# A change to a kernel

A Trainium2 kernel in Tile. Each change is traced through the code before it is run; then its result is given, and at the end why.

## The inputs

The reference program's inputs, by name, type and shape:

~~~text
x: float32 [3125, 256]
src: int32 [103125]
dst: int32 [103125]
L0_gnn_W_rel: float32 [256, 512]
L0_gnn_b_rel: float32 [512]
L0_gnn_W_root: float32 [256, 512]
L0_gnn_W_ih: float32 [2048, 512]
L0_gnn_W_hh: float32 [2048, 512]
L0_gnn_b_ih: float32 [2048]
L0_gnn_b_hh: float32 [2048]
L0_gnn_W_fc: float32 [512, 256]
L0_gnn_b_fc: float32 [256]
L0_mix_kln_weight: float32 [8, 1, 32]
L0_mix_kln_bias: float32 [8, 1, 32]
L0_mix_vln_weight: float32 [8, 1, 32]
L0_mix_vln_bias: float32 [8, 1, 32]
L0_ffn_Wr: float32 [256, 8]
L0_ffn_br: float32 [8]
L0_ffn_ln_g: float32 [8, 256]
L0_ffn_ln_b: float32 [8, 256]
L0_ffn_W1: float32 [8, 256, 1024]
L0_ffn_b1: float32 [8, 1024]
L0_ffn_W2: float32 [8, 1024, 256]
L0_ffn_b2: float32 [8, 256]
~~~

## The kernel

This version passes the check below. Parts that the changes do not touch are left out, as marked.

~~~python
from contextlib import ExitStack
import concourse.bass as bass
import concourse.tile as tile
from concourse import mybir
from concourse.bass import ds
from concourse.masks import make_identity
from concourse._compat import with_exitstack
F32 = mybir.dt.float32
I32 = mybir.dt.int32
BF16 = mybir.dt.bfloat16
F32R = mybir.dt.float32r
AF = mybir.ActivationFunctionType
OP = mybir.AluOpType
AX = mybir.AxisListType
N = 3125
C = 256
P = 126
T = 25
LAST = N - (T - 1) * P
NP = T * P
TQ = 4
KC = C // 128
HEADS = 8
HC = C // HEADS
DH = 512
KH = DH // 128
NE = 8
HID = 1024
KF = HID // 128
LN_EPS = 1e-5
MIX_EPS = 1e-5
D = 6
NG = NP // D
GQ = 5
GP = NG // GQ
SB = 256
NX = N // SB + 1
NBLK = 2 * N // SB + NE
SURE = 2 * N // SB + NE // 2
R = -(-N // SB) * SB
ROW = C + NE + 1
XROWS = NE * R + SB
KS = 2 * KC + KF
G = 8
GE = 256
GH = GE // 128
DT = D * T
BANK = 3
AC = 252
TB = 5
FAR = 1 << 20
MAGIC = 12582912.0
NONE = 3e38
@with_exitstack
def gps_layer(
    ctx: ExitStack,
    tc: tile.TileContext,
    n_edges: int,
    x, src, dst,
    W_rel, b_rel, W_root, W_ihT, b_ih, b_hh, W_fc, b_fc,
    kln_w, kln_b, vln_w, vln_b,
    Wr, br, ln_g, ln_b, W1, b1, W2, b2,
    out,
):
    nc = tc.nc
    NCP = src.shape[1]
    ROWS = -(-(NP + 128) // 128) * 128
    const = ctx.enter_context(tc.tile_pool(name="const", bufs=1))
    main = ctx.enter_context(tc.tile_pool(name="main", bufs=1))
    gw = ctx.enter_context(tc.tile_pool(name="gw", bufs=1))
    stat = ctx.enter_context(tc.tile_pool(name="stat", bufs=4))
    psum = ctx.enter_context(tc.tile_pool(name="psum", bufs=1, space=bass.MemoryType.PSUM))
    dram = ctx.enter_context(tc.tile_pool(name="dram", bufs=1, space=bass.MemoryType.DRAM))
    def ps_tr():
        return psum.tile([128, 512], F32, tag="tr", name="ps_tr", bufs=2)
    def ps_mm():
        return psum.tile([128, 512], F32, tag="mm", name="ps_mm", bufs=3)
    def ps_o():
        return psum.tile([128, 512], F32, tag="o", name="ps_o", bufs=3)
    def rows_of(vec, n, parts):
        return bass.AP(tensor=vec.tensor, offset=vec.offset, ap=[[0, parts], [1, n]])
    xn_dram = dram.tile([NP, C], F32, name="xn_dram")
    xT_dram = dram.tile([128, KC, NP], F32, name="xT_dram")
    root_dram = dram.tile([128, KH, NP], F32, name="root_dram")
    agg_dram = dram.tile([ROWS, C], F32, name="agg_dram")
    xs_dram = dram.tile([XROWS, ROW], F32, name="xs_dram")
    acc_dram = dram.tile([N + 128, C], F32, name="acc_dram")
    ends_dram = dram.tile([NCP + GH, 128, 2], F32, name="ends_dram")
    def tiles_of(ap, t0, t1):
        return ap[t0 * P:t1 * P, :].rearrange("(t p) c -> p t c", p=P)
    def load_nodes(to, t0, t1):
        if t1 == T:
            nc.vector.memset(to[:, T - 1 - t0, :], 0.0)
            nc.sync.dma_start(to[:LAST, T - 1 - t0, :], x[(T - 1) * P:N, :])
            t1 = T - 1
        if t1 > t0:
            nc.sync.dma_start(to[:, :t1 - t0, :], tiles_of(x, t0, t1))
    aggT = main.tile([128, KC, NP], F32, name="aggT")
    edges = ExitStack()
    ep = edges.enter_context(tc.tile_pool(name="edges", bufs=1))
    rowT = ep.tile([128, NG, GH], BF16, name="rowT")
    keyT = ep.tile([128, NG, GH], BF16, name="keyT")
    hi = ep.tile([P, T, C], F32R, name="hi")
    lo = ep.tile([P, T, C], F32R, name="lo")
    two = ep.tile([128, 1, DT, GH], BF16, name="two")
    jp = edges.enter_context(tc.tile_pool(name="adj", bufs=2))
    A0 = jp.tile([P, T, AC], F32R, name="A0", bufs=1)
    nodes = ExitStack()
    np_ = nodes.enter_context(tc.tile_pool(name="nodes", bufs=1))
    xn = np_.tile([P, T, C], F32, name="xn")
    found = ExitStack()
    sp = found.enter_context(tc.tile_pool(name="find", bufs=1, side="right"))
    raw = sp.tile([128, 2, NCP], I32, name="raw")
    firsts = sp.tile([GP, NCP], I32, name="firsts")
    behind = sp.tile([128, NCP], I32, name="behind")
    nc.vector.memset(behind[96:, :], FAR)
    wroot = gw.tile([128, KC, DH], F32, name="wroot")
    nc.sync.dma_start(raw[:, 0, :], dst)
    nc.sync.dma_start(raw[:, 1, :], src)
    nc.sync.dma_start(firsts, dst[0:1, :].to_broadcast([GP, NCP]))
    for b in range(T // TB):
        load_nodes(xn[:, b * TB:(b + 1) * TB, :], b * TB, (b + 1) * TB)
        if b == 1:
            nc.sync.dma_start(wroot, W_root.rearrange("(k p) m -> p k m", p=128))
    nc.sync.dma_start(behind[:112, :], dst[1:113, :])
    nc.sync.dma_start(behind[111:127, :], dst[112:, :])
    nc.sync.dma_start(behind[127:, :NCP - 1], dst[0:1, 1:])
    ident = const.tile([128, 128], F32, name="ident")
    make_identity(nc, ident)
    cols = const.tile([128, 128], F32, name="cols")
    nc.gpsimd.iota(cols, pattern=[[1, 128]], base=0, channel_multiplier=0,
                   allow_small_or_imprecise_dtypes=True)
    part = const.tile([128, 1], F32, name="part")
    nc.gpsimd.iota(part, pattern=[[0, 1]], base=0, channel_multiplier=1,
                   allow_small_or_imprecise_dtypes=True)
    limit = sp.tile([GP, GQ], F32, name="limit")
    nc.gpsimd.iota(limit, pattern=[[D * GP, GQ]], base=0, channel_multiplier=D,
                   allow_small_or_imprecise_dtypes=True)
    ones = const.tile([128, 128], F32, name="ones")
    nc.vector.memset(ones, 1.0)
    eps = const.tile([128, 1], F32, name="eps")
    nc.vector.memset(eps, LN_EPS)
    two_f = sp.tile([128, DT], F32, name="two_f")
    nc.gpsimd.iota(two_f, pattern=[[1, DT]], base=0, channel_multiplier=0,
                   allow_small_or_imprecise_dtypes=True)
    def moments(srcs):
        n = len(srcs)
        mv = stat.tile([P, TB, 2], F32, name="mv")
        for i, ap in enumerate(srcs):
            st = stat.tile([P, 6], F32, name="bn")
            nc.vector.bn_stats(st, ap)
            nc.vector.bn_aggr(mv[:, i, :], st)
        rs = stat.tile([P, TB], F32, name="rs")
        nc.scalar.activation(rs[:, :n], mv[:, :n, 1], AF.Sqrt, bias=eps[:P])
        nc.vector.reciprocal(rs[:, :n], rs[:, :n])
        return mv, rs
    def layernorm(dst_ap, src_ap):
        mv, rs = moments([src_ap])
        nc.vector.tensor_scalar(dst_ap, src_ap, mv[:, 0, 0:1], rs[:, 0:1],
                                op0=OP.subtract, op1=OP.mult)
    def transposed(dst_ap, srcs):
        pt = ps_tr()
        for i, s in enumerate(srcs):
            nc.tensor.transpose(pt[:, i * P:(i + 1) * P], s, ident[:P, :P])
        nc.vector.tensor_copy(dst_ap, pt[:, :len(srcs) * P])
    kvbd = const.tile([128, KC, 128], F32, name="kvbd")
    def columns_of(ap, k, name):
        of = gw.tile([128, k], F32, name=name)
        nc.sync.dma_start(of, ap)
        return of
    brel = columns_of(b_rel, KH, "brel")
    wcol = gw.tile([128, 2, KC], F32, name="wcol")
    for i, ap in enumerate((kln_w, kln_b)):
        nc.sync.dma_start(wcol[:, i, :], ap.rearrange("(k p) -> p k", p=128))
    wrow = gw.tile([128, 2, KC, 128], F32, name="wrow")
    for i, ap in enumerate((vln_w, vln_b)):
        nc.sync.dma_start(wrow[:, i].rearrange("p k c -> p (k c)"), rows_of(ap, C, 128))
    bfc = gw.tile([P, 1, C], F32, name="bfc")
    nc.sync.dma_start(bfc[:, 0, :], rows_of(b_fc, C, P))
    bg = columns_of(b_ih, 4 * KH, "bg").rearrange("p (g k) -> p g k", g=4)
    bg2 = columns_of(b_hh, 4 * KH, "bg2").rearrange("p (g k) -> p g k", g=4)
    wr = gw.tile([128, KC, NE], F32, name="wr")
    nc.sync.dma_start(wr, Wr.rearrange("(k p) e -> p k e", p=128))
    brb = gw.tile([P, 1, NE], F32, name="brb")
    nc.sync.dma_start(brb[:, 0, :], rows_of(br, NE, P))
    small = gw.tile([128, KS, NE], F32, name="small")
    ofs = [columns_of(ap, NE * k, f"of{k}{i}")
           for i, (ap, k) in enumerate(((ln_g, KC), (ln_b, KC), (b1, KF)))]
    total_i = const.tile([128, 1], I32, name="total_i")
    def find():
        rows = sp.tile([128, NCP // 128 + 1, 128, 2], F32, name="rows", tag="both")
        nr = -(-NCP // 128)
        nf, left = NCP // 128, NCP % 128
        nc.gpsimd.memset(rows[:, nf, :, 0], float(FAR))
        nc.gpsimd.memset(rows[:, nf, :, 1], 0.0)
        for i in range(2):
            ends = sp.tile([128, NCP], F32, name="ends", tag="ends", bufs=2)
            nc.vector.tensor_copy(ends, raw[:, i, :])
            for r in range(0, nr, 4):
                pt = ps_tr()
                m = min(4, nr - r)
                for j in range(m):
                    w = min(128, NCP - 128 * (r + j))
                    nc.tensor.transpose(pt[:w, 128 * j:128 * j + 128],
                                        ends[:, 128 * (r + j):128 * (r + j) + w], ident)
                whole_ = m if NCP >= 128 * (r + m) else m - 1
                if whole_:
                    nc.scalar.copy(rows[:, r:r + whole_, :, i],
                                   pt[:, :whole_ * 128].rearrange("p (r e) -> p r e", e=128))
                if whole_ < m:
                    nc.scalar.copy(rows[:left, r + whole_, :, i],
                                   pt[:left, whole_ * 128:m * 128])
        nc.scalar.dma_start(ends_dram[:nf * 128, :, :].rearrange("(r p) e o -> p r e o", p=128),
                            rows[:, :nf, :, :])
        pins.append(nc.scalar.dma_start(ends_dram[nf * 128:, :, :], rows[:left + GH, nf, :, :]))
        below = sp.tile([GP, GQ], F32, name="below")
        scr = sp.tile([GP, NCP], F32, name="scr", tag="ends", bufs=2)
        for q in range(GQ):
            nc.vector.tensor_scalar(scr, firsts, limit[:, q:q + 1], None, op0=OP.is_lt, op1=OP.add,
                                    accum_out=below[:, q:q + 1])
        at = sp.tile([GP, GQ], F32, name="at")
        nc.vector.tensor_scalar(at, below, -1.0, 0.0, op0=OP.add, op1=OP.max)
        at_i = sp.tile([GP, GQ], I32, name="at_i")
        pins.append(nc.vector.tensor_copy(at_i, at))
        near = sp.tile([GP, GQ, 128, 2], F32, name="near", tag="near")
        for q in range(GQ):
# ... lines 227 to 234 left out
        begin_i = sp.tile([GP, GQ], I32, name="begin_i")
        nc.vector.scalar_tensor_tensor(begin_i, at, 128.0, below, op0=OP.mult, op1=OP.add)
        both = sp.tile([GP, GQ, GE, 2], F32, name="both", tag="both")
# ... lines 238 to 244 left out
        st_ = sp.tile([GP, GQ, GE], F32, name="st_", tag="near")
        full = sp.tile([128, GQ], F32, name="full")
# ... lines 247 to 259 left out
        wrong = const.tile([128, 2], F32, name="wrong")
        order = sp.tile([128, NCP], F32, name="order", tag="ends", bufs=2)
# ... lines 262 to 266 left out
        total_f = const.tile([128, 1], F32, name="total_f")
        nc.vector.tensor_reduce(total_f, pw[:, :2], AX.X, OP.add)
        off = const.tile([128, 1], F32, name="off")
        nc.vector.tensor_scalar(off, total_f, 1.0, float(FAR), op0=OP.min, op1=OP.mult)
        nc.vector.tensor_copy(total_i, total_f)
        for q in range(GQ):
            pt = ps_tr()
            for o, of in enumerate((g_src, key)):
                for h in range(GH):
                    nc.tensor.transpose(pt[:, (o * GH + h) * GP:(o * GH + h + 1) * GP],
                                        of[:, q, h * 128:h * 128 + 128], ident[:GP, :GP])
            nc.scalar.copy(rowT[:, q * GP:(q + 1) * GP, :],
                           pt[:, :GH * GP].rearrange("p (h g) -> p g h", h=GH))
            nc.vector.tensor_scalar(keyT[:, q * GP:(q + 1) * GP, :],
                                    pt[:, GH * GP:2 * GH * GP].rearrange("p (h g) -> p g h", h=GH),
                                    off, None, op0=OP.add)
    def norm(b):
        s = slice(TB * b, TB * b + TB)
        mv, rs = moments([xn[:, t, :] for t in range(s.start, s.stop)])
        for i, t in enumerate(range(s.start, s.stop)):
            nc.vector.tensor_scalar(xn[:, t, :], xn[:, t, :], mv[:, i, 0:1], rs[:, i:i + 1],
                                    op0=OP.subtract, op1=OP.mult)
        nc.scalar.copy(hi[:, s, :], xn[:, s, :])
        nc.sync.dma_start(tiles_of(xn_dram, s.start, s.stop), xn[:, s, :])
    def root(t0):
        ts = range(t0, min(T, t0 + TQ))
        n = len(ts) * P
        xt = np_.tile([128, KC, TQ * P], F32, name="xt", bufs=2)
        for k in range(KC):
            pt = ps_tr()
            for i, t in enumerate(ts):
                nc.tensor.transpose(pt[:, i * P:(i + 1) * P], xn[:, t, 128 * k:128 * k + 128],
                                    ident[:P, :P])
            nc.scalar.copy(xt[:, k, :n], pt[:, :n])
        nc.sync.dma_start(xT_dram[:, :, t0 * P:t0 * P + n], xt[:, :, :n])
        for m in range(KH):
            pm = ps_mm()
            for k in range(KC):
                nc.tensor.matmul(pm[:, :n], wroot[:, k, 128 * m:128 * m + 128], xt[:, k, :n],
                                 start=(k == 0), stop=(k == KC - 1))
            hr = np_.tile([128, TQ * P], F32, name="hr", bufs=6)
            nc.scalar.activation(hr[:, :n], pm[:, :n], AF.Identity, bias=brel[:, m:m + 1])
            nc.sync.dma_start(root_dram[:, m, t0 * P:t0 * P + n], hr[:, :n])
    def build(A, g, c0, m):
        hr = jp.tile([128, BANK, P, GH], BF16, name="hr")
        hk = jp.tile([128, BANK, DT, GH], BF16, name="hk")
        for to, of, w in ((hr, rowT, P), (hk, keyT, DT)):
            row = nc.vector.tensor_tensor(
                to[:, :m], two[:, :, :w, :].to_broadcast([128, m, w, GH]),
                of[:, g:g + m, None, :].to_broadcast([128, m, w, GH]), OP.is_equal)
        pa = ps_mm()
        for i in range(m):
            for h in range(GH):
                mm = nc.tensor.matmul(pa[:P, i * DT:(i + 1) * DT], hr[:, i, :, h], hk[:, i, :, h],
                                      start=(h == 0), stop=(h == GH - 1))
        copy = nc.scalar.copy(A[:, :, c0:c0 + m * D],
                              pa[:P, :m * DT].rearrange("p (d t) -> p t d", t=T))
        return mm, row, copy
    cuts = [*range(0, NP, AC), NP]
    chunks = list(zip(cuts, cuts[1:]))
    def builds(A, c):
        d0, d1 = chunks[c]
        for d in range(d0, d1, BANK * D):
            yield build(A, d // D, d - d0, min(BANK, (d1 - d) // D))
    pins = []
    steps = find()
    next(steps)
    with ExitStack() as queued:
        for ins in pins:
            queued.enter_context(tc.issue_after(ins.ins))
        norm(0)
    root(0)
    norm(1)
    next(steps)
    nc.vector.tensor_copy(two[:, 0], two_f[:, :, None].to_broadcast([128, DT, GH]))
    root(TQ)
    norm(2)
    root(2 * TQ)
    for _ in steps:
        pass
    norm(3)
    root(3 * TQ)
    norm(4)
    found.close()
    for b in range(T // TB):
        u = slice(b * TB, b * TB + TB)
        nc.vector.tensor_tensor(lo[:, u, :], xn[:, u, :], hi[:, u, :], OP.subtract)
    parts = builds(A0, 0)
    for t0 in range(4 * TQ, T, TQ):
        root(t0)
        for _ in range(5):
            next(parts, None)
    nodes.close()
    gl = ctx.enter_context(tc.tile_pool(name="gl", bufs=1, side="right"))
    wrel = gl.tile([128, KC, DH], F32, name="wrel")
    nc.sync.dma_start(wrel, W_rel.rearrange("(k p) m -> p k m", p=128))
    wih = gl.tile([128, KH, 3, DH], F32, name="wih")
# ... lines 364 to 366 left out
    wfc = gl.tile([128, KH, C], F32, name="wfc")
    nc.sync.dma_start(wfc, W_fc.rearrange("(k p) m -> p k m", p=128))
    keep = ctx.enter_context(tc.tile_pool(name="keep", bufs=1, side="right"))
    nc.gpsimd.tensor_tensor(bg, bg, bg2, OP.add)
    o = 0
    for of in ofs:
# ... lines 373 to 375 left out
    tri = keep.tile([P, P], BF16, name="tri")
    nc.gpsimd.tensor_scalar(tri, cols[:P, :P], part[:P], None, op0=OP.is_gt)
    onesb = keep.tile([P, 128], BF16, name="onesb")
    nc.gpsimd.memset(onesb, 1.0)
    first = keep.tile([128, 1, NE], F32, name="first")
    nc.gpsimd.tensor_scalar(first[:, 0, :], cols[:, :NE], float(R), None, op0=OP.mult)
    token = keep.tile([P, T], I32, name="token")
    nc.gpsimd.iota(token, pattern=[[P, T]], base=0, channel_multiplier=1)
    valid = keep.tile([P, 1], F32, name="valid")
    nc.gpsimd.tensor_scalar(valid, part[:P], float(LAST), None, op0=OP.is_lt)
    seen = keep.tile([P, NE], BF16, name="seen")
    nc.gpsimd.memset(seen, 0.0)
    heads = keep.tile([128, 128], F32, name="heads")
    nc.gpsimd.memset(heads, 0.0)
    for i in range(128 // HC):
        nc.gpsimd.memset(heads[i * HC:(i + 1) * HC, i * HC:(i + 1) * HC], 1.0 / N)
    blank = keep.tile([128, ROW], F32, name="blank")
    nc.gpsimd.memset(blank, 0.0)
    nc.gpsimd.iota(blank[:, C + NE:].bitcast(I32), pattern=[[0, 1]], base=N, channel_multiplier=1)
    xs_b = xs_dram.rearrange("(n p) c -> p n c", p=128)
    nb = XROWS // 128
    FILL = 53
    mix = ExitStack()
    mp = mix.enter_context(tc.tile_pool(name="mix", bufs=2, side="right"))
    pkv = []
    nh = TB * HEADS
    batches = {}
    def halves(v):
        return [v.rearrange("p (t k h) c -> p t k h c", t=TB, k=KC)[:, :, h] for h in range(KC)]
    def fetch(b):
        q = mp.tile([P, nh, HC], F32, name="q")
        nc.sync.dma_start(q.rearrange("p (t h) c -> p t (h c)", t=TB),
                          tiles_of(xn_dram, TB * b, TB * b + TB))
        batches[b] = (q,)
    def differences(b):
        q, = batches[b]
        mean = stat.tile([P, nh], F32, name="hmean", bufs=2)
        nc.vector.tensor_reduce(mean, q, AX.X, OP.add)
        nc.vector.tensor_scalar(mean, mean, 1.0 / HC, None, op0=OP.mult)
        nc.gpsimd.tensor_tensor(q, q, mean[:, :, None].to_broadcast([P, nh, HC]), OP.subtract)
    def squares(b):
        dn = mp.tile([P, TB, KC, 132], F32, name="dn")
        nc.gpsimd.memset(dn[:, :, :, 128:], 1.0)
        parts = [dn[:, :, h, :128].rearrange("p t (h c) -> p t h c", c=HC) for h in range(KC)]
        batches[b] += dn, parts
        for h in range(KC):
            nc.scalar.activation(parts[h], halves(batches[b][0])[h], AF.Square)
    def sums(b):
        std = stat.tile([P, nh, 1], F32, name="hstd", bufs=2)
        for h in range(KC):
            nc.vector.tensor_reduce(halves(std)[h][:, :, :, 0], batches[b][2][h], AX.X, OP.add)
        batches[b] += (std,)
    def deviations(b):
        std = batches[b][3]
        nc.scalar.activation(std, std, AF.Sqrt, scale=1.0 / (HC - 1))
    def normed(b):
        q, dn, parts, std = batches[b]
        nc.vector.tensor_scalar(std, std, MIX_EPS, None, op0=OP.add)
        nc.vector.reciprocal(std, std)
        for h in range(KC):
            nc.gpsimd.tensor_tensor(parts[h], halves(q)[h],
                                    halves(std)[h].to_broadcast([P, TB, HEADS // KC, HC]), OP.mult)
    def products(b):
        if not pkv:
            pkv.extend(ps_tr() for _ in range(KC))
        q, dn, parts, std = batches.pop(b)
        for i in range(TB):
            t = TB * b + i
            n = P if t < T - 1 else LAST
            for h in range(KC):
                nc.tensor.matmul(pkv[h][:, :132], dn[:n, i, h, :128], dn[:n, i, h, :],
                                 start=(t == 0), stop=(t == T - 1))
    def mixed():
        for h in range(KC):
            S = mp.tile([128, 132], F32, name="S")
            nc.vector.tensor_copy(S, pkv[h][:, :132])
            kw, kb = wcol[:, 0, h:h + 1], wcol[:, 1, h:h + 1]
            vw, vb = wrow[:, 0, h, :], wrow[:, 1, h, :]
            pt = ps_mm()
            nc.tensor.transpose(pt[:, :128], S[:, 128:129].to_broadcast([128, 128]), ident)
            kn = mp.tile([128, 128], F32, name="kn")
            nc.vector.tensor_scalar(kn, S[:, :128], kw, None, op0=OP.mult)
            nc.vector.scalar_tensor_tensor(kn, pt[:, :128], kb, kn, op0=OP.mult, op1=OP.add)
            k1 = mp.tile([128, 1], F32, name="k1")
            nc.vector.tensor_scalar(k1, kb, float(N), None, op0=OP.mult)
            nc.vector.scalar_tensor_tensor(k1, S[:, 128:129], kw, k1, op0=OP.mult, op1=OP.add)
            nc.vector.tensor_tensor(kn, kn, vw, OP.mult)
            nc.vector.scalar_tensor_tensor(kn, vb, k1, kn, op0=OP.mult, op1=OP.add)
            nc.vector.tensor_tensor(kn, kn, heads, OP.mult)
            nc.vector.tensor_tensor(kvbd[:, h, :], kn, ident, OP.add)
    def inputs(t0):
        n = min(TQ, T - t0) * P
        xT = inp.tile([128, KC, TQ * P], F32, name="xT")
        nc.sync.dma_start(xT[:, :, :n], xT_dram[:, :, t0 * P:t0 * P + n])
        root = inp.tile([128, KH, TQ * P], F32, name="root", bufs=1)
        nc.sync.dma_start(root[:, :, :n], root_dram[:, :, t0 * P:t0 * P + n])
        return xT, root
    queue = {}
    nb_ = T // TB
    for b in range(nb_):
        for c, i, step in ((b, 7, fetch), (b + 1, 1, differences), (b + 1, 6, squares),
                           (b + 1, 9, sums), (b + 1, 11, deviations), (b + 2, 1, normed),
                           (b + 2, 9, products)):
            queue.setdefault((c, i), []).append((step, b))
    with tc.tile_pool(name="odd", bufs=1) as op_:
        As = [A0, op_.tile([P, T, AC], F32R, name="A1")]
        for c, (d0, d1) in enumerate(chunks):
            n = d1 - d0
            A = As[c % 2]
            parts = builds(As[(c + 1) % 2], c + 1) if c + 1 < len(chunks) else iter(())
            pg = [ps_o() for _ in range(KC)]
            def bank(i):
                built = next(parts, None)
                if built is None:
                    return
                with ExitStack() as queued:
                    for ins in built:
                        queued.enter_context(tc.issue_after(ins.ins))
                    for step, b in queue.pop((c, i), ()):
                        step(b)
            for t in range(T):
                for k in range(KC):
                    for of in (hi, lo):
                        last = nc.tensor.matmul(pg[k][:, :n], of[:, t, 128 * k:128 * k + 128],
                                                A[:, t, :n], start=(t == 0 and of is hi),
                                                stop=(t == T - 1 and of is lo))
                if t % 2:
                    bank(t // 2)
            for i in range(T // 2, -(-AC // (BANK * D))):
                bank(i)
            for k in range(KC):
                nc.vector.tensor_copy(aggT[:, k, d0:d1], pg[k][:, :n])
            if c == nb_ + 3:
                mixed()
                mix.close()
                inp = ctx.enter_context(tc.tile_pool(name="inp", bufs=2, side="right"))
                ready = inputs(0)
            i = FILL * (c - 2 - nb_)
            if 0 <= i < nb:
                w = min(FILL, nb - i)
                fill = nc.sync.dma_start(xs_b[:, i:i + w, :],
                                         blank[:, None, :].to_broadcast([128, w, ROW]))
                tc.add_manual_dep(fill.ins, last.ins.name, mybir.DependencyInfo(
                    mybir.DependencyClass.Sync, mybir.DependencyReason.DATA), reason="later")
    assert not queue
    edges.close()
    total = nc.values_load(total_i[0:1, 0:1], min_val=0, max_val=128 * NCP + NG)
    with tc.If(total > 0):
        with tc.tile_pool(name="any", bufs=1) as ap_:
            zero = ap_.tile([128, C], F32, name="zero")
# ... lines 526 to 528 left out
            before = ap_.tile([128, 128], F32, name="before")
            nc.vector.tensor_scalar(before, cols, part, None, op0=OP.is_lt)
            spare = ap_.tile([128, 1], F32, name="spare")
            nc.vector.tensor_scalar(spare, part, float(NP), None, op0=OP.add)
            with tc.For_i(0, NCP, 1) as g:
                ge = ap_.tile([128, 2], I32, name="ge")
                nc.sync.dma_start(ge[:, 0:1], src[:, ds(g, 1)])
                nc.sync.dma_start(ge[:, 1:2], dst[:, ds(g, 1)])
                gd = ap_.tile([128, 1], F32, name="gd")
                nc.vector.tensor_copy(gd, ge[:, 1:2])
                real = ap_.tile([128, 1], F32, name="real")
                nc.vector.tensor_scalar(real, gd, float(N), None, op0=OP.is_lt)
                xg = ap_.tile([128, C], F32, name="xg")
# ... lines 542 to 546 left out
                same = ap_.tile([128, 128], F32, name="same")
# ... lines 548 to 550 left out
                sums = ap_.tile([128, C], F32, name="sums")
                nc.scalar.copy(sums, po[:, :C])
                scr2 = ap_.tile([128, 128], F32, name="scr2")
                rank = ap_.tile([128, 1], F32, name="rank")
                nc.vector.scalar_tensor_tensor(scr2, same, 1.0, before, op0=OP.mult,
                                               op1=OP.mult, accum_out=rank)
                lead = ap_.tile([128, 1], F32, name="lead")
                nc.vector.scalar_tensor_tensor(lead, rank, 0.0, real, op0=OP.is_equal, op1=OP.mult)
                to = ap_.tile([128, 1], F32, name="to")
                nc.vector.tensor_tensor(to, gd, spare, OP.subtract)
                nc.vector.tensor_tensor(to, to, lead, OP.mult)
                to_i = ap_.tile([128, 1], I32, name="to_i")
# ... lines 563 to 566 left out
            for t0 in range(0, T, TQ):
                ts = range(t0, min(T, t0 + TQ))
                ag = ap_.tile([P, TQ, C], F32, name="ag")
# ... lines 570 to 577 left out
    ew = ctx.enter_context(tc.tile_pool(name="ew", bufs=3, side="right"))
    with tc.tile_pool(name="gnn", bufs=1) as hp, tc.tile_pool(name="rt", bufs=2) as rp:
        CT = TQ * P
        def chunk(t0):
# ... lines 582 to 585 left out
            base = rp.tile([P, TQ, C], F32, name="base")
# ... lines 587 to 590 left out
            hT = hp.tile([128, KH, CT], F32, name="hT")
# ... lines 592 to 599 left out
            hl = hp.tile([128, KH, CT], F32, name="hl")
            for m in range(KH):
                act = hp.tile([128, 3, CT], F32, name="act", bufs=2)
# ... lines 603 to 613 left out
            xl = rp.tile([P, TQ, C], F32, name="xl")
            rows = rp.tile([P, TQ, ROW], F32, name="rows")
# ... lines 616 to 628 left out
            lT = rp.tile([128, KC, CT], F32, name="lT", bufs=1)
# ... lines 630 to 638 left out
            def wide(name):
                return rp.tile([P, TQ, NE], F32, name=name)[:, :nt, :]
            def row(name):
                return rp.tile([P, TQ], F32, name=name)[:, :nt]
            def over(r):
                return r[:, :, None].to_broadcast(shape)
# ... lines 645 to 673 left out
            chosen = rp.tile([P, TQ, NE], BF16, name="chosen")[:, :nt, :]
# ... lines 675 to 683 left out
            prior = rp.tile([P, TQ, NE], BF16, name="prior")
# ... lines 685 to 695 left out
            for r in range(2):
                mine = wide(f"mine{r}")
                nc.vector.tensor_tensor(mine, slot, hits[r], OP.mult)
                at = rp.tile([P, TQ], F32, name=f"at{r}")
                nc.vector.tensor_reduce(at[:, :nt], mine, AX.X, OP.add)
                at_i = rp.tile([P, TQ], I32, name=f"at_i{r}")
# ... lines 702 to 712 left out
    ND = NBLK - NE
    with tc.tile_pool(name="plan", bufs=1) as lp:
        steps = lp.tile([128, 1, NX - 1], F32, name="steps")
        nc.vector.tensor_scalar(steps[:, 0, :], cols[:, :NX - 1], 1.0, float(SB),
                                op0=OP.add, op1=OP.mult)
        upto = lp.tile([128, NE, NE], F32, name="upto")
# ... lines 719 to 722 left out
        held = lp.tile([128, NE], F32, name="held")
        nc.vector.tensor_copy(held, pc)
        full = lp.tile([128, NE, NX - 1], F32, name="full")
        nc.vector.tensor_tensor(full, held[:, :, None].to_broadcast([128, NE, NX - 1]),
                                steps.to_broadcast([128, NE, NX - 1]), OP.is_gt)
        more = lp.tile([128, 1, NE], F32, name="more")
        nc.vector.tensor_reduce(more[:, 0, :], full, AX.X, OP.add)
        nc.vector.tensor_tensor(upto, upto, more.to_broadcast([128, NE, NE]), OP.mult)
        ends = lp.tile([128, 1, NE], F32, name="ends")
        nc.vector.tensor_reduce(ends[:, 0, :], upto, AX.X, OP.add)
        past = lp.tile([128, ND, NE], F32, name="past")
        nc.vector.tensor_tensor(past, cols[:, :ND, None].to_broadcast([128, ND, NE]),
                                ends.to_broadcast([128, ND, NE]), OP.is_ge)
        who = lp.tile([128, ND, 1], F32, name="who")
        nc.vector.tensor_reduce(who[:, :, 0], past, AX.X, OP.add)
        nc.vector.tensor_tensor(past, past, more.to_broadcast([128, ND, NE]), OP.mult)
        gone = lp.tile([128, ND], F32, name="gone")
        nc.vector.tensor_reduce(gone, past, AX.X, OP.add)
        nc.vector.tensor_tensor(gone, cols[:, :ND], gone, OP.subtract)
        nc.vector.tensor_scalar(gone, gone, 1.0, float(SB), op0=OP.add, op1=OP.mult)
        nc.vector.scalar_tensor_tensor(gone, who[:, :, 0], float(R), gone, op0=OP.mult, op1=OP.add)
        nc.vector.tensor_scalar(gone, gone, float(NE * R), None, op0=OP.min)
        begin_i = keep.tile([128, ND], I32, name="begin_i")
        nc.vector.tensor_copy(begin_i, gone)
        is_who = keep.tile([128, ND, NE], F32, name="is_who")
        nc.vector.tensor_tensor(is_who, who.to_broadcast([128, ND, NE]),
                                cols[:, None, :NE].to_broadcast([128, ND, NE]), OP.is_equal)
        nc.vector.tensor_scalar(gone, who[:, :, 0], float(NE - 1), None, op0=OP.min)
        who_i = keep.tile([128, ND], I32, name="who_i")
        nc.vector.tensor_copy(who_i, gone)
        used_i = keep.tile([128, 1], I32, name="used_i")
        nc.vector.tensor_copy(used_i, ends[:, 0, NE - 1:])
    SP = (mybir.EngineType.SP,)
    NH = SB // 128
    with tc.tile_pool(name="ffn", bufs=2) as fp:
        def block(b):
            if b < NE:
                begin, e = b * R, b
                xs_b, w1_b, w2_b = xs_dram[begin:begin + SB, :], W1[e], W2[e]
                b2_b = b2[e:e + 1, :]
            else:
                j = b - NE
                begin = nc.values_load(begin_i[0:1, j:j + 1], engines=SP, min_val=0, max_val=NE * R)
                e = nc.values_load(who_i[0:1, j:j + 1], engines=SP, min_val=0, max_val=NE - 1)
                xs_b = xs_dram[ds(begin, SB), :]
                w1_b, w2_b = (w[ds(e, 1), :, :].rearrange("o r m -> (o r) m") for w in (W1, W2))
                b2_b = b2[ds(e, 1), :]
            w1 = ew.tile([128, KC, HID], F32, name="w1")
            w2 = ew.tile([128, KF, C], F32, name="w2")
            nc.sync.dma_start(w1, w1_b.rearrange("(k p) m -> p k m", p=128))
            nc.sync.dma_start(w2, w2_b.rearrange("(k p) m -> p k m", p=128))
            b2s = ew.tile([128, C], F32, name="b2s")
# ... lines 775 to 777 left out
            else:
                all_ = fp.tile([128, KS, NE], F32, name="all_")
                nc.vector.tensor_tensor(all_, small,
                                        is_who[:, j:j + 1, :].to_broadcast([128, KS, NE]), OP.mult)
                sm = fp.tile([128, KS], F32, name="sm")
                nc.vector.tensor_reduce(sm, all_, AX.X, OP.add)
            lng, lnb, b1s = sm[:, :KC], sm[:, KC:2 * KC], sm[:, 2 * KC:]
            xs = fp.tile([128, NH, ROW], F32, name="xs", bufs=3)
# ... lines 786 to 791 left out
            xe = fp.tile([128, KC, SB], F32, name="xe")
            for k in range(KC):
                nc.vector.tensor_scalar(xe[:, k, :], pt[:, k * SB:(k + 1) * SB],
                                        lng[:, k:k + 1], lnb[:, k:k + 1], op0=OP.mult, op1=OP.add)
            hf = fp.tile([128, KF, SB], F32, name="hf")
            for m in range(KF):
                pm = ps_mm()[:, :SB]
                for k in range(KC):
                    nc.tensor.matmul(pm, w1[:, k, 128 * m:128 * m + 128], xe[:, k, :],
                                     start=(k == 0), stop=(k == KC - 1))
                nc.scalar.activation(hf[:, m, :], pm, AF.Gelu, bias=b1s[:, m:m + 1])
            for h in range(NH):
                if b < NE:
                    gate = xs[:, h, C + e:C + e + 1]
                else:
                    gate = fp.tile([128, 1], F32, name="gate", bufs=4)
                    scr = fp.tile([128, NE], F32, name="scr", bufs=4)
                    nc.vector.scalar_tensor_tensor(scr, xs[:, h, C:C + NE], 1.0, is_who[:, j, :],
                                                   op0=OP.mult, op1=OP.mult, accum_out=gate)
                po = ps_o()[:, :C]
                for m in range(KF):
                    nc.tensor.matmul(po, hf[:, m, 128 * h:128 * h + 128], w2[:, m, :],
                                     start=(m == 0), stop=(m == KF - 1))
                y = fp.tile([128, C], F32, name="y", bufs=4)
                nc.vector.tensor_tensor(y, po, b2s, OP.add)
                nc.vector.tensor_scalar(y, y, gate, None, op0=OP.mult)
                nc.gpsimd.indirect_dma_start(
                    out=acc_dram[:, :],
                    out_offset=bass.IndirectOffsetOnAxis(ap=xs[:, h, C + NE:].bitcast(I32), axis=0),
                    in_=y, in_offset=None, compute_op=OP.add)
        for b in range(SURE):
            block(b)
        used = nc.values_load(used_i[0:1, 0:1], min_val=0, max_val=ND)
        for b0, b1 in ((SURE, SURE + 1), (SURE + 1, NBLK)):
            with tc.If(used > b0 - NE):
                for b in range(b0, b1):
                    block(b)
    nc.sync.dma_start(out, acc_dram[:N, :])
def kernel(**inputs):
    import numpy as _np
    import concourse.bacc as _bacc
    import concourse.tile as _tile
# ... lines 834 to 837 left out
    n_pad = -n_edges % (128 * G)
    def edges(v, fill):
        return _np.concatenate([v, _np.full(n_pad, fill, v.dtype)]).reshape(-1, 128).T
    def columns(v):
        return v.reshape(-1, 128).T
# ... lines 843 to 869 left out
    for name, v in ordered.items():
        v = _np.ascontiguousarray(v)
        arrays[f"in_{name}_dram"] = v
        args.append(nc.dram_tensor(f"in_{name}_dram", v.shape, _mybir.dt.from_np(v.dtype),
                                   kind="ExternalInput").ap())
    args.append(nc.dram_tensor("out_0_dram", a["x"].shape, F32, kind="ExternalOutput").ap())
# ... lines 876 to 880 left out
~~~

## The check

Each version is built for the chip and then run in the instruction-level simulator with its race detector on. The run must end, and the outputs must be finite and agree with the reference within bounds. A version can fail by a data race, a semaphore race, a deadlock, NaN or inf, wrong values, a read of memory that it has not written, or a refusal by the build. The simulator fills memory that was never written with NaN and refuses most reads of bytes that still belong to an earlier tile. Tile gives a tile its slot at its first write; tiles of one tag take their slots in the order in which the code first writes them, while other ready work may be reordered; a deadlock over slots is found when the kernel is built.

## Change 1, to the kernel above

~~~diff
--- before.py
+++ after.py
@@ -42,11 +42,13 @@
 XROWS = NE * R + SB
 KS = 2 * KC + KF
 G = 8
+NH = SB // 128
 GE = 256
 GH = GE // 128
 DT = D * T
 BANK = 3
 AC = 252
+NB = AC // (BANK * D)
 TB = 5
 FAR = 1 << 20
 MAGIC = 12582912.0
@@ -115,13 +117,18 @@
     behind = sp.tile([128, NCP], I32, name="behind")
     nc.vector.memset(behind[96:, :], FAR)
     wroot = gw.tile([128, KC, DH], F32, name="wroot")
-    nc.sync.dma_start(raw[:, 0, :], dst)
-    nc.sync.dma_start(raw[:, 1, :], src)
-    nc.sync.dma_start(firsts, dst[0:1, :].to_broadcast([GP, NCP]))
+    def columns_of(ap, k, name):
+        of = gw.tile([128, k], F32, name=name)
+        nc.sync.dma_start(of, ap)
+        return of
     for b in range(T // TB):
         load_nodes(xn[:, b * TB:(b + 1) * TB, :], b * TB, (b + 1) * TB)
-        if b == 1:
+        if b == 0:
+            nc.sync.dma_start(raw[:, 0, :], dst)
+            nc.sync.dma_start(raw[:, 1, :], src)
             nc.sync.dma_start(wroot, W_root.rearrange("(k p) m -> p k m", p=128))
+            nc.sync.dma_start(firsts, dst[0:1, :].to_broadcast([GP, NCP]))
+            brel = columns_of(b_rel, KH, "brel")
     nc.sync.dma_start(behind[:112, :], dst[1:113, :])
     nc.sync.dma_start(behind[111:127, :], dst[112:, :])
     nc.sync.dma_start(behind[127:, :NCP - 1], dst[0:1, 1:])
@@ -164,11 +171,6 @@
             nc.tensor.transpose(pt[:, i * P:(i + 1) * P], s, ident[:P, :P])
         nc.vector.tensor_copy(dst_ap, pt[:, :len(srcs) * P])
     kvbd = const.tile([128, KC, 128], F32, name="kvbd")
-    def columns_of(ap, k, name):
-        of = gw.tile([128, k], F32, name=name)
-        nc.sync.dma_start(of, ap)
-        return of
-    brel = columns_of(b_rel, KH, "brel")
     wcol = gw.tile([128, 2, KC], F32, name="wcol")
     for i, ap in enumerate((kln_w, kln_b)):
         nc.sync.dma_start(wcol[:, i, :], ap.rearrange("(k p) -> p k", p=128))
@@ -195,7 +197,7 @@
         nc.gpsimd.memset(rows[:, nf, :, 1], 0.0)
         for i in range(2):
             ends = sp.tile([128, NCP], F32, name="ends", tag="ends", bufs=2)
-            nc.vector.tensor_copy(ends, raw[:, i, :])
+            nc.scalar.copy(ends, raw[:, i, :])
             for r in range(0, nr, 4):
                 pt = ps_tr()
                 m = min(4, nr - r)
@@ -212,7 +214,7 @@
                                    pt[:left, whole_ * 128:m * 128])
         nc.scalar.dma_start(ends_dram[:nf * 128, :, :].rearrange("(r p) e o -> p r e o", p=128),
                             rows[:, :nf, :, :])
-        pins.append(nc.scalar.dma_start(ends_dram[nf * 128:, :, :], rows[:left + GH, nf, :, :]))
+        nc.scalar.dma_start(ends_dram[nf * 128:, :, :], rows[:left + GH, nf, :, :])
         below = sp.tile([GP, GQ], F32, name="below")
         scr = sp.tile([GP, NCP], F32, name="scr", tag="ends", bufs=2)
         for q in range(GQ):
@@ -284,10 +286,11 @@
         s = slice(TB * b, TB * b + TB)
         mv, rs = moments([xn[:, t, :] for t in range(s.start, s.stop)])
         for i, t in enumerate(range(s.start, s.stop)):
-            nc.vector.tensor_scalar(xn[:, t, :], xn[:, t, :], mv[:, i, 0:1], rs[:, i:i + 1],
-                                    op0=OP.subtract, op1=OP.mult)
+            normed = nc.vector.tensor_scalar(xn[:, t, :], xn[:, t, :], mv[:, i, 0:1], rs[:, i:i + 1],
+                                             op0=OP.subtract, op1=OP.mult)
         nc.scalar.copy(hi[:, s, :], xn[:, s, :])
         nc.sync.dma_start(tiles_of(xn_dram, s.start, s.stop), xn[:, s, :])
+        return normed
     def root(t0):
         ts = range(t0, min(T, t0 + TQ))
         n = len(ts) * P
@@ -330,13 +333,11 @@
             yield build(A, d // D, d - d0, min(BANK, (d1 - d) // D))
     pins = []
     steps = find()
-    next(steps)
-    with ExitStack() as queued:
-        for ins in pins:
-            queued.enter_context(tc.issue_after(ins.ins))
-        norm(0)
+    with tc.issue_after(norm(0).ins):
+        next(steps)
     root(0)
-    norm(1)
+    with tc.issue_after(pins.pop().ins):
+        norm(1)
     next(steps)
     nc.vector.tensor_copy(two[:, 0], two_f[:, :, None].to_broadcast([128, DT, GH]))
     root(TQ)
@@ -389,16 +390,11 @@
     nc.gpsimd.memset(heads, 0.0)
     for i in range(128 // HC):
         nc.gpsimd.memset(heads[i * HC:(i + 1) * HC, i * HC:(i + 1) * HC], 1.0 / N)
-    blank = keep.tile([128, ROW], F32, name="blank")
-    nc.gpsimd.memset(blank, 0.0)
-    nc.gpsimd.iota(blank[:, C + NE:].bitcast(I32), pattern=[[0, 1]], base=N, channel_multiplier=1)
-    xs_b = xs_dram.rearrange("(n p) c -> p n c", p=128)
-    nb = XROWS // 128
-    FILL = 53
     mix = ExitStack()
     mp = mix.enter_context(tc.tile_pool(name="mix", bufs=2, side="right"))
     pkv = []
     nh = TB * HEADS
+    MS = -(-nh // NB)
     batches = {}
     def halves(v):
         return [v.rearrange("p (t k h) c -> p t k h c", t=TB, k=KC)[:, :, h] for h in range(KC)]
@@ -407,38 +403,42 @@
         nc.sync.dma_start(q.rearrange("p (t h) c -> p t (h c)", t=TB),
                           tiles_of(xn_dram, TB * b, TB * b + TB))
         batches[b] = (q,)
-    def differences(b):
+    def means(b):
         q, = batches[b]
         mean = stat.tile([P, nh], F32, name="hmean", bufs=2)
         nc.vector.tensor_reduce(mean, q, AX.X, OP.add)
-        nc.vector.tensor_scalar(mean, mean, 1.0 / HC, None, op0=OP.mult)
-        nc.gpsimd.tensor_tensor(q, q, mean[:, :, None].to_broadcast([P, nh, HC]), OP.subtract)
-    def squares(b):
-        dn = mp.tile([P, TB, KC, 132], F32, name="dn")
-        nc.gpsimd.memset(dn[:, :, :, 128:], 1.0)
-        parts = [dn[:, :, h, :128].rearrange("p t (h c) -> p t h c", c=HC) for h in range(KC)]
-        batches[b] += dn, parts
-        for h in range(KC):
-            nc.scalar.activation(parts[h], halves(batches[b][0])[h], AF.Square)
-    def sums(b):
-        std = stat.tile([P, nh, 1], F32, name="hstd", bufs=2)
-        for h in range(KC):
-            nc.vector.tensor_reduce(halves(std)[h][:, :, :, 0], batches[b][2][h], AX.X, OP.add)
-        batches[b] += (std,)
+        nc.vector.tensor_scalar(mean, mean, -1.0 / HC, None, op0=OP.mult)
+        batches[b] += (mean,)
+    def differences(b, i):
+        q, mean = batches[b]
+        for j in range(MS * i, min(nh, MS * i + MS)):
+            nc.scalar.activation(q[:, j, :], q[:, j, :], AF.Identity, bias=mean[:, j:j + 1])
+    def squares(b, h):
+        if h == 0:
+            dn = mp.tile([P, TB, KC, 132], F32, name="dn", bufs=1)
+            nc.gpsimd.memset(dn[:, :, :, 128:], 1.0)
+            std = stat.tile([P, nh, 1], F32, name="hstd", bufs=2)
+            batches[b] += (dn, [dn[:, :, h, :128].rearrange("p t (h c) -> p t h c", c=HC)
+                                for h in range(KC)], std)
+        nc.scalar.activation(batches[b][3][h], halves(batches[b][0])[h], AF.Square)
+    def sums(b, h):
+        nc.vector.tensor_reduce(halves(batches[b][4])[h][:, :, :, 0], batches[b][3][h],
+                                AX.X, OP.add)
     def deviations(b):
-        std = batches[b][3]
+        std = batches[b][4]
         nc.scalar.activation(std, std, AF.Sqrt, scale=1.0 / (HC - 1))
-    def normed(b):
-        q, dn, parts, std = batches[b]
+    def scales(b):
+        std = batches[b][4]
         nc.vector.tensor_scalar(std, std, MIX_EPS, None, op0=OP.add)
         nc.vector.reciprocal(std, std)
-        for h in range(KC):
-            nc.gpsimd.tensor_tensor(parts[h], halves(q)[h],
-                                    halves(std)[h].to_broadcast([P, TB, HEADS // KC, HC]), OP.mult)
+    def normed(b, h):
+        q, _, _, parts, std = batches[b]
+        nc.vector.tensor_tensor(parts[h], halves(q)[h],
+                                halves(std)[h].to_broadcast([P, TB, HEADS // KC, HC]), OP.mult)
     def products(b):
         if not pkv:
             pkv.extend(ps_tr() for _ in range(KC))
-        q, dn, parts, std = batches.pop(b)
+        dn = batches.pop(b)[2]
         for i in range(TB):
             t = TB * b + i
             n = P if t < T - 1 else LAST
@@ -473,10 +473,12 @@
     queue = {}
     nb_ = T // TB
     for b in range(nb_):
-        for c, i, step in ((b, 7, fetch), (b + 1, 1, differences), (b + 1, 6, squares),
-                           (b + 1, 9, sums), (b + 1, 11, deviations), (b + 2, 1, normed),
-                           (b + 2, 9, products)):
-            queue.setdefault((c, i), []).append((step, b))
+        for c, i, step, *of in (
+                (0, 7, fetch), (0, 11, means), *((1, i, differences, i) for i in range(NB)),
+                (2, 1, squares, 0), (2, 2, squares, 1), (2, 4, sums, 0), (2, 5, sums, 1),
+                (2, 7, deviations), (2, 9, scales), (2, 10, normed, 0), (2, 11, normed, 1),
+                (3, 1, products)):
+            queue.setdefault((2 * b + c, i), []).append((step, b, *of))
     with tc.tile_pool(name="odd", bufs=1) as op_:
         As = [A0, op_.tile([P, T, AC], F32R, name="A1")]
         for c, (d0, d1) in enumerate(chunks):
@@ -491,32 +493,25 @@
                 with ExitStack() as queued:
                     for ins in built:
                         queued.enter_context(tc.issue_after(ins.ins))
-                    for step, b in queue.pop((c, i), ()):
-                        step(b)
+                    for step, *of in queue.pop((c, i), ()):
+                        step(*of)
+            i = 0
             for t in range(T):
                 for k in range(KC):
                     for of in (hi, lo):
-                        last = nc.tensor.matmul(pg[k][:, :n], of[:, t, 128 * k:128 * k + 128],
-                                                A[:, t, :n], start=(t == 0 and of is hi),
-                                                stop=(t == T - 1 and of is lo))
-                if t % 2:
-                    bank(t // 2)
-            for i in range(T // 2, -(-AC // (BANK * D))):
-                bank(i)
+                        nc.tensor.matmul(pg[k][:, :n], of[:, t, 128 * k:128 * k + 128],
+                                         A[:, t, :n], start=(t == 0 and of is hi),
+                                         stop=(t == T - 1 and of is lo))
+                while i < min(NB, t * NB // (T - 3)):
+                    bank(i)
+                    i += 1
             for k in range(KC):
-                nc.vector.tensor_copy(aggT[:, k, d0:d1], pg[k][:, :n])
-            if c == nb_ + 3:
+                nc.scalar.copy(aggT[:, k, d0:d1], pg[k][:, :n])
+            if c == 2 * nb_ + 1:
                 mixed()
                 mix.close()
                 inp = ctx.enter_context(tc.tile_pool(name="inp", bufs=2, side="right"))
                 ready = inputs(0)
-            i = FILL * (c - 2 - nb_)
-            if 0 <= i < nb:
-                w = min(FILL, nb - i)
-                fill = nc.sync.dma_start(xs_b[:, i:i + w, :],
-                                         blank[:, None, :].to_broadcast([128, w, ROW]))
-                tc.add_manual_dep(fill.ins, last.ins.name, mybir.DependencyInfo(
-                    mybir.DependencyClass.Sync, mybir.DependencyReason.DATA), reason="later")
     assert not queue
     edges.close()
     total = nc.values_load(total_i[0:1, 0:1], min_val=0, max_val=128 * NCP + NG)
@@ -739,8 +734,9 @@
         gone = lp.tile([128, ND], F32, name="gone")
         nc.vector.tensor_reduce(gone, past, AX.X, OP.add)
         nc.vector.tensor_tensor(gone, cols[:, :ND], gone, OP.subtract)
-        nc.vector.tensor_scalar(gone, gone, 1.0, float(SB), op0=OP.add, op1=OP.mult)
-        nc.vector.scalar_tensor_tensor(gone, who[:, :, 0], float(R), gone, op0=OP.mult, op1=OP.add)
+        rank = lp.tile([128, ND], F32, name="rank")
+        nc.vector.tensor_scalar(rank, gone, 1.0, float(SB), op0=OP.add, op1=OP.mult)
+        nc.vector.scalar_tensor_tensor(gone, who[:, :, 0], float(R), rank, op0=OP.mult, op1=OP.add)
         nc.vector.tensor_scalar(gone, gone, float(NE * R), None, op0=OP.min)
         begin_i = keep.tile([128, ND], I32, name="begin_i")
         nc.vector.tensor_copy(begin_i, gone)
@@ -750,10 +746,24 @@
         nc.vector.tensor_scalar(gone, who[:, :, 0], float(NE - 1), None, op0=OP.min)
         who_i = keep.tile([128, ND], I32, name="who_i")
         nc.vector.tensor_copy(who_i, gone)
+        left = lp.tile([128, NBLK, 1], F32, name="left")
+        nc.vector.tensor_copy(left[:, :NE, 0], held)
+        nc.vector.tensor_tensor(past, is_who, held[:, None, :].to_broadcast([128, ND, NE]), OP.mult)
+        nc.vector.tensor_reduce(left[:, NE:, 0], past, AX.X, OP.add)
+        nc.vector.tensor_tensor(left[:, NE:, 0], left[:, NE:, 0], rank, OP.subtract)
+        lanes = lp.tile([128, 1, NH], F32, name="lanes")
+        for h in range(NH):
+            nc.vector.tensor_scalar(lanes[:, :, h], part, 128.0 * h, None, op0=OP.add)
+        real = keep.tile([128, NBLK, NH], F32, name="real")
+        nc.vector.tensor_tensor(real, lanes.to_broadcast([128, NBLK, NH]),
+                                left.to_broadcast([128, NBLK, NH]), OP.is_lt)
+        spare = keep.tile([128, NBLK, NH], F32, name="spare")
+        nc.vector.tensor_scalar(spare, real, -1.0, 1.0, op0=OP.mult, op1=OP.add)
+        nc.vector.tensor_scalar(left[:, 0, :], part, float(N), None, op0=OP.add)
+        nc.vector.tensor_scalar(spare, spare, left[:, 0, :], None, op0=OP.mult)
         used_i = keep.tile([128, 1], I32, name="used_i")
         nc.vector.tensor_copy(used_i, ends[:, 0, NE - 1:])
     SP = (mybir.EngineType.SP,)
-    NH = SB // 128
     with tc.tile_pool(name="ffn", bufs=2) as fp:
         def block(b):
             if b < NE:
@@ -800,6 +810,11 @@
                     nc.tensor.matmul(pm, w1[:, k, 128 * m:128 * m + 128], xe[:, k, :],
                                      start=(k == 0), stop=(k == KC - 1))
                 nc.scalar.activation(hf[:, m, :], pm, AF.Gelu, bias=b1s[:, m:m + 1])
+            to = fp.tile([128, NH], I32, name="to", bufs=4)
+            for h in range(NH):
+                nc.vector.tensor_scalar(to[:, h:h + 1], xs[:, h, C + NE:].bitcast(I32),
+                                        real[:, b, h:h + 1], spare[:, b, h:h + 1],
+                                        op0=OP.mult, op1=OP.add)
             for h in range(NH):
                 if b < NE:
                     gate = xs[:, h, C + e:C + e + 1]
@@ -817,7 +832,7 @@
                 nc.vector.tensor_scalar(y, y, gate, None, op0=OP.mult)
                 nc.gpsimd.indirect_dma_start(
                     out=acc_dram[:, :],
-                    out_offset=bass.IndirectOffsetOnAxis(ap=xs[:, h, C + NE:].bitcast(I32), axis=0),
+                    out_offset=bass.IndirectOffsetOnAxis(ap=to[:, h:h + 1], axis=0),
                     in_=y, in_offset=None, compute_op=OP.add)
         for b in range(SURE):
             block(b)
~~~

### Trace

1. Hunks in order.
 - Constants `NH`, `NB = AC // (BANK * D)` move or appear.
 - Loads: `raw`, `wroot`, `firsts` and `brel` are issued inside the `b == 0` trip; `columns_of` moves up.
 - `find`: `ends` is copied on ScalarE; the `ends_dram` pin is dropped.
 - `norm` returns its last VectorE instruction, and the `issue_after` wiring changes.
 - `blank`, `xs_b` (outer), `nb`, `FILL` and the fill of `xs_dram` go.
 - Mixer steps are split: `means`, `differences(b, i)`, `squares(b, h)`, `sums`, `scales`, `normed`; tag `dn` gets one slot.
 - The queue table, the bank pacing, the aggT evacuation on ScalarE and the `mixed` chunk index change.
 - Plan: new `rank`, `left`, `lanes`, `real`, `spare`.
 - Block: new `to`, used as the scatter offset.

2. Loads. Each consumer reads under the same name: `raw` in `find`, `brel` in `root`, `wroot` in `root`. `columns_of` is defined before `brel = columns_of(b_rel, KH, "brel")` and before the later calls for `bg`, `bg2` and `ofs`. Only issue order changed; the tile accesses carry the data dependencies.

3. Is `pins.pop()` safe? The first `next(steps)` runs `find` to its first yield. All printed lines up to `pins.append(nc.vector.tensor_copy(at_i, at))` contain no yield, so one pin exists when `norm(1)` is queued behind it. Does the reversed order form a cycle? Vector work of `find` follows the last VectorE instruction of `norm(0)`, which needs only `xn`, `eps` and a ScalarE Sqrt. None of those needs `find`. `norm(1)` follows `at_i`, which needs `firsts` and `limit`. No edge returns.

4. `nc.scalar.copy(ends, raw[:, i, :])` reads int32 and writes fp32 in SBUF. ScalarE computes in fp32 internally; node ids and `FAR` = 2^20 are below 2^24, so the values stay exact.

5. Chunks and banks. NP = 3150, AC = 252: 13 chunks, the last 126 wide. A full chunk has 252/18 = 14 builds, and NB = 14. Pacing: t = 0 gives 0; t = 12 gives 168//22 = 7; t = 24 gives min(14, 15) = 14. All builds run. Does `bank` drop queued steps when `built is None`? During c = 11 only 7 builds exist, so i ≥ 7 returns early. The entries at c = 11 are `(3, 1, products)` for b = 4, at i = 1. At c = 10 all of i = 1..11 have builds. The maximum key is c = 11, so `assert not queue` holds, and `mixed` runs at c = 2·5+1 = 11, after the last products.

6. Mixer tuples. After `means`: (q, mean). `differences` unpacks two at c = 2b+1. With nh = 40, MS = 3: i = 0 takes 0..2, i = 6 takes 18..20, i = 13 takes 39 only; all 40 are covered once. The mean is scaled by -1/HC, so Identity with that bias subtracts. `squares(b, 0)` extends to (q, mean, dn, parts, std); indices 3, 4 and `pop(b)[2]` match. In the list comprehension `h` has its own scope, so `batches[b][3][h]` uses the argument.

7. Does one `dn` slot lock? `dn` of b is first written at (2b+2, 1); `dn` of b-1 is last read by products at (2b+1, 1), earlier in code. q has two slots and each q ends at (2b+2, 11) while b+1 fetches at (2b+2, 7): two live at most. `hmean` and `hstd` have two each. `pkv` takes both `tr` slots at c = 3 when roots are done, and `mixed` uses `mm`. No slot cycle shows.

8. `normed` on VectorE has two SBUF inputs, both starting at partition 0, so the different-quadrant hazard in the Trainium skill's VectorE page does not arise. The aggT copy on ScalarE reads PSUM, writes SBUF and is tracked through the tile. Both are legal.

9. Plan values. `rank` = (gone+1)·SB. `left` is `held` for the first NE blocks, and the expert's count minus `rank` for the rest. A dummy block has `who` = NE, so `is_who` is all 0, and rank ≥ 256 makes `left` ≤ -256: no real row. `real` compares p+128h with `left`. `spare` = (1-real)(N+p). Overwriting `left[:, 0, :]` follows the read for `real`. Highest index 3125+127 = 3252, within `acc_dram`'s 3253 rows.

10. `to` in `block`: int32 token × real + spare. With real = 0 and a NaN-filled word, the int32 pattern is a finite integer, times 0 plus N+p: the index is safe. So the offset is masked. What of the rest of the row?

11. Who writes `xs_dram`? Before, `fill = nc.sync.dma_start(xs_b[:, i:i + w, :], blank...)` wrote all XROWS rows. That write is gone, and no other printed line replaces it. Printed masking (`valid`, slots) suggests the token scatter in `chunk` writes one row per chosen expert, 2·3125 = 6250 rows; those lines are partly left out.

12. Who reads it? SURE = 24+4 = 28 blocks always run, each over 256 rows: `xs_b ... = xs_dram[begin:begin + SB, :]` and `xs_dram[ds(begin, SB), :]`. 28·256 = 7168 row reads. Used blocks cover each real row once, so at least 918 rows read are not token rows. For a dummy, `begin` is clamped to NE·R, the tail of SB rows that only the fill wrote. These rows hold the NaN fill.

13. Does any line clear the data? `real` touches only `to`. The exact load and transpose are among the left-out lines 786 to 791, but `xe` is made from `pt` and feeds `nc.tensor.matmul(pm, w1..., xe...)`. A NaN row becomes a NaN column of `xe`, of `hf`, and a NaN row of `po` and `y`; `gate` from `xs[:, h, C + e:...]` is NaN too. `y` is then added into rows N+p.

14. Could it remain in the spare rows? A matmul keeps token columns apart, and `out` copies `acc_dram[:N]`. But the step from token rows to channel rows is a PE transpose into `pt`. The Trainium skill's TensorE page gives it as `in.T @ identity`: taken as arithmetic, NaN·0 summed over the token partitions would spoil the real tokens of every partly filled 128-row group. If it is pure movement, NaN stays in the spare rows of `acc_dram`, yet it still occurs in intermediates. The check names reads of unwritten memory and NaN or inf as failures.

15. Weighing. The scheduling, slot and index changes close. The remaining fault is met on every schedule: rows of `xs_dram` that only the removed fill wrote are read and computed on, with just the scatter index masked. The forecast is NaN. The doubt is whether the transpose isolates it and whether intermediates are inspected; an unwritten-read label is the close alternative.

Verdict before the run: it produces NaN or inf (chance of passing: 30 in 100).

### Result

The version produced NaN or inf.

~~~text
NonfiniteError: xs_dram_76 has 48230 nan elements, 71.09375%
~~~

## Trying a fix

Steps 11 and 12 found it: `xs_dram` is loaded where only the removed fill wrote. With `ROW` = 265, the 48230 elements are 182 rows, and 71.09375% is 182 of `SB` = 256: one block with 74 written rows. Masking `to` comes after the load, so memory must be finite first.

~~~diff
--- before.py
+++ after.py
@@ -393,4 +393,9 @@
     mix = ExitStack()
     mp = mix.enter_context(tc.tile_pool(name="mix", bufs=2, side="right"))
+    blank = mp.tile([128, ROW], F32, name="blank", bufs=1)
+    nc.gpsimd.memset(blank, 0.0)
+    xs_b = xs_dram.rearrange("(n p) c -> p n c", p=128)
+    nb = XROWS // 128
+    FILL = 53
     pkv = []
     nh = TB * HEADS
@@ -500,7 +505,7 @@
                 for k in range(KC):
                     for of in (hi, lo):
-                        nc.tensor.matmul(pg[k][:, :n], of[:, t, 128 * k:128 * k + 128],
-                                         A[:, t, :n], start=(t == 0 and of is hi),
-                                         stop=(t == T - 1 and of is lo))
+                        last = nc.tensor.matmul(pg[k][:, :n], of[:, t, 128 * k:128 * k + 128],
+                                                A[:, t, :n], start=(t == 0 and of is hi),
+                                                stop=(t == T - 1 and of is lo))
                 while i < min(NB, t * NB // (T - 3)):
                     bank(i)
@@ -513,4 +518,11 @@
                 inp = ctx.enter_context(tc.tile_pool(name="inp", bufs=2, side="right"))
                 ready = inputs(0)
+            i = FILL * (c - 2 - nb_)
+            if 0 <= i < nb:
+                w = min(FILL, nb - i)
+                fill = nc.sync.dma_start(xs_b[:, i:i + w, :],
+                                         blank[:, None, :].to_broadcast([128, w, ROW]))
+                tc.add_manual_dep(fill.ins, last.ins.name, mybir.DependencyInfo(
+                    mybir.DependencyClass.Sync, mybir.DependencyReason.DATA), reason="later")
     assert not queue
     edges.close()
~~~

Four fills at c = 7 to 10 write 53 + 53 + 53 + 51 = 210 groups, all 26880 rows, before the token scatter. Zeros suffice, since `real` and `spare` now supply the padding index. `blank` takes 1060 bytes per partition in `mix`, where one `dn` slot of 5280 went, and is gone before `inp` and the pools after it. What remains is a hidden fault in the new plan arithmetic or in left-out lines; passing is likely. Chance of passing: 85 in 100.

The patched version passed the check.

The pass confirms that rows of `xs_dram` left unwritten were the fault; the patched version was not run on a chip. It cures this by writing all 26880 rows, but gives up the change's removal of the fill; the masked `to` stays. "before the token scatter" rests on left-out lines of `chunk`. If padding rows cannot reach token rows in the transpose, then on a chip the fill only quiets the check. The manual dependency on `last` was not tested alone.

## Why change 1 failed

The deciding rule comes from the check: memory never written is filled with NaN, and a load must find its bytes written, whatever later becomes of the result. Before the change the same whole-block loads were protected by the kernel's own fill.

On a chip the harm is unclear. Unwritten DRAM would hold arbitrary bytes, and `to` sends such rows to N + p, outside `acc_dram[:N]`. Whether a stale NaN could cross tokens in the transpose depends on left-out lines and on transpose behaviour that no run shows.

The trace in hindsight. Steps 11 and 12 decided it, and their counts of 7168 and 918 hold.

Steps 11 to 14 rested partly on left-out lines: the token scatter in `chunk` and the load and transpose in `block`. Step 12's tail of rows "that only the fill wrote" is unshown, since where invalid lanes scatter is not printed.

Step 15's doubt whether intermediates are inspected is settled: the message names `xs_dram` itself, so the transpose question never had to be answered. Steps 5 to 7, on queue coverage and slots, recount correctly, and the patched version passed with those parts of the change in place. The trace named no second fault, and the run showed none.

To carry over. When a change removes the initial fill of a buffer and masks only the indices derived from it, count the rows each later load takes against the rows still written; masking the destination does not make the loaded rows written.
